# A change to a kernel

A Trainium2 kernel in raw Bass. Each change is traced through the code before it is run; then its result is given, and at the end why.

## The inputs

From the reference program:

~~~python
kernel_name = 'mk_recurrent_d2_jaxref_r4_09f4bf'
~~~

The reference program's inputs, by name, type and shape:

~~~text
L0_attn_x: float32 [4, 1024, 256]
L0_attn_h_filter: float32 [4, 256]
L0_attn_g_filter: float32 [4, 256]
L0_attn_h_synth: float32 [4, 256]
L0_attn_g_synth: float32 [4, 256]
L0_attn_norm_gamma: float32 [256]
L0_attn_norm_beta: float32 [256]
L0_ffn_w1_w: float32 [1024, 256]
L0_ffn_w1_s: float32 [1024]
L0_ffn_w2_w: float32 [1024, 256]
L0_ffn_w2_s: float32 [1024]
L0_ffn_h1_w: float32 [1024, 1024]
L0_ffn_h1_s: float32 [1024]
L0_ffn_h2_w: float32 [1024, 1024]
L0_ffn_h2_s: float32 [1024]
L0_ffn_w3_w: float32 [256, 1024]
L0_ffn_w3_s: float32 [256]
L1_attn_ln1_g: float32 [256]
L1_attn_ln1_b: float32 [256]
L1_attn_Wd: float32 [256, 256]
L1_attn_bd: float32 [256]
L1_attn_Wbc: float32 [32, 256]
L1_attn_bbc: float32 [32]
L1_attn_A_log: float32 [256, 16]
L1_attn_D: float32 [256]
L1_attn_ln2_g: float32 [256]
L1_attn_ln2_b: float32 [256]
L1_attn_W1: float32 [1024, 256]
L1_attn_b1: float32 [1024]
L1_attn_W2: float32 [256, 1024]
L1_attn_b2: float32 [256]
L1_ffn_norm_weight: float32 [256]
L1_ffn_gate_weight: bfloat16 [8, 256]
L1_ffn_gate_bias: bfloat16 [8]
L1_ffn_mlp1_weight: bfloat16 [8, 512, 256]
L1_ffn_mlp1_bias: bfloat16 [8, 512]
L1_ffn_mlp2_weight: bfloat16 [8, 256, 256]
L1_ffn_mlp2_bias: bfloat16 [8, 256]
~~~

## The kernel

This version passes the check below. Parts that the changes do not touch are left out, as marked.

~~~python
from contextlib import ExitStack
import concourse.bass as bass
from concourse import mybir
F32 = mybir.dt.float32
F32R = mybir.dt.float32r
F16 = mybir.dt.float16
BF16 = mybir.dt.bfloat16
ALU = mybir.AluOpType
ACT = mybir.ActivationFunctionType
AX_X = mybir.AxisListType.X
P = 128
B, L, D = 4, 1024, 256
KD = D // P
F = 1024
KF = F // P
N = 512
NC = L // N
NS = 16
# ... lines 19 to 27 left out
PACK = {}
# ... lines 29 to 40 left out
LB_STEPS = 3
# ... lines 42 to 48 stand in the diff
LAG = 2
# ... lines 50 to 60 stand in the diff
    @property
    def batch(self):
        return self.per * self.unit
# ... lines 64 to 66 left out
    def at(self, b, k):
        return (b + 1 + self.layer) * self.batch + k * self.unit
class Wave:
    def __init__(self, tag, place, at, y0, sqb, rsb, xr):
        half, quarter = N, N // 2
# ... lines 72 to 94 left out
def build(nc, a):
    ctx = ExitStack()
    with ctx:
# ... lines 98 to 109 left out
        gx = sb("gx", [P, KD, L], F32)
        x2 = sb("x2", [P, KD, L], F32)
# ... lines 112 to 133 left out
        eps = sb("eps", [P, 1], F32)
# ... lines 135 to 165 left out
        wave = Wave("", r1, 0, 43008, 33792, 18432, 38912)
# ... lines 167 to 177 left out
        rsm = r1("rsm", 45056, [P, N], F32)
        xrms = r1("xrms", 47104, [P, KD, N], F32)
        sq2 = r1("sq2", 40960, [P, KD, N], F32)
        rs3 = r1("rs3", 49152, [P, N], F32)
# ... lines 182 to 199 left out
        psy, psf = ps("psy"), ps("psf")
        psu = ctx.enter_context(nc.psum_tensor("psu", [P, 4, N], F32))
        psg, psb = psu[:, 0:2], psu[:, 2:4]
# ... lines 203 to 209 left out
        def chunk(t, c):
            return t[:, :, c * N:(c + 1) * N]
# ... lines 212 to 216 left out
        lf_bank = [psy[:, 0], psf[:, 0]]
# ... lines 218 to 225 left out
        signals_early, signals_late = [], []
        signals = signals_late
        layer = 0
        def sig(name, per, unit=1):
            s = Signal(ctx.enter_context(nc.semaphore(name)), layer, per, unit)
            signals.append(s)
            return s
        def one(name):
            return ctx.enter_context(nc.semaphore(name))
        packs_in = one("packs_in")
        w12_in = one("w12_in")
        h1_in = one("h1_in")
        h2_in = one("h2_in")
# ... lines 239 to 258 left out
        h_f = sig("h_f", NC * KF)
# ... lines 260 to 262 left out
        g1_f = sig("g1_f", NC * KF)
# ... lines 264 to 266 left out
        g2_f = sig("g2_f", NC * KF)
# ... lines 268 to 290 left out
        xr_in = sig("xr_in", NC, 16)
# ... lines 292 to 298 stand in the diff
        le_var = sig("le_var", NC)
# ... lines 300 to 322 left out
        lf_var = sig("lf_var", NC)
        lf_ln = sig("lf_ln", NC)
        lf_rstd = sig("lf_rstd", NC)
        lf_step = sig("lf_step", 2 * NC)
# ... lines 327 to 334 left out
        m_ms = sig("m_ms", NC)
        m_rms = sig("m_rms", NC)
        m_ln = sig("m_ln", NC)
# ... lines 338 to 347 left out
        Q = NC * NQ
        p1_mm = sig("p1_mm", Q)
        gmin_done = sig("gmin_done", Q)
        lin_done = sig("lin_done", Q)
        sg_done = sig("sg_done", Q)
        scaled = sig("scaled", Q)
        af_done = sig("af_done", Q)
# ... lines 355 to 359 left out
        moe_g = sig("moe_g", NC)
# ... lines 361 to 372 stand in the diff
        ends = [0]
# ... lines 374 to 382 stand in the diff
                      for task in range(3 * KF) for half in range(2)]
            return [(task, half) for at, task, half in starts if lo <= at < hi]
        @block.sync
        def _(sp):
            for s in signals_early + signals_late:
                sp.sem_inc(s.sem, s.start)
            def load_x(b, row):
                for c in range(NC):
                    sp.wait_ge(y_done.sem, y_done.at(b - 1, 1))
                    sp.dma_start(xn_chunk(c), a["x"][row][:, :, c * N:(c + 1) * N]).then_inc(x_in[c].sem, 16)
            def load_hidden(b):
                sp.wait_ge(head_done.sem, head_done.at(b, NC))
                sp.wait_ge(c_mm.sem, c_mm.at(b, NS))
                sp.dma_start(wf1[:], a["wf1"]).then_inc(wf1_in.sem, 16)
            def load_experts(b):
                sp.wait_ge(y_acc.sem, y_acc.at(b, NC * NS))
                sp.dma_start(mw1[:], a["mlp1_w"]).then_inc(mw_in.sem, 16)
                sp.dma_start(mw2[:], a["mlp2_w"]).then_inc(mw_in.sem, 16)
            def load_residual(b, row, w):
                for c in range(NC):
                    if w is wave:
                        sp.wait_ge(gate0.sem, gate0.at(b, NC))
                        sp.wait_ge(nf_done.sem, nf_done.at(b - 1, NC))
                    else:
# ... lines 407 to 416 stand in the diff
            sp.dma_start(gbias[:], a["gate_b"]).then_inc(packs_in, 16)
            load_x(0, 0)
            sp.wait_ge(h2_in, 16)
            sp.dma_start(wf2[:], a["wf2"]).then_inc(wl1_in, 16)
# ... lines 421 to 458 stand in the diff
            pool.dma_start(w2[:], a["w2"]).then_inc(w12_in, 16)
# ... lines 460 to 488 left out
            def ffn_task(b, c, task):
                kind, m = divmod(task, KF)
                k = c * KF + m
                if kind == 0:
                    pool.wait_ge(h_hi.sem, h_hi.at(b, k + 1))
                    pool.tensor_tensor(hp[:, 1, m], tf[:, m % 2], hp[:, 0, m], ALU.subtract)\
                        .then_inc(h_lo.sem, 1)
                elif kind == 2:
                    pool.wait_ge(g2_hi.sem, g2_hi.at(b, k + 1))
                    pool.tensor_tensor(g2p[:, m % 2, 1], tf[:, m % 2], g2p[:, m % 2, 0].bitcast(F32),
                                       ALU.subtract).then_inc(g2_lo.sem, 1)
# ... lines 500 to 544 left out
            def batch(b0, b1, last=False):
# ... lines 546 to 554 left out
                ahead = 0 if b0 is not None else b1
# ... lines 556 to 571 left out
                gated_out(b1, 1, ahead)
# ... lines 573 to 585 stand in the diff
            lo, hi = PACK["A_log"]
            act.activation(aneg[:], pk[:, lo:hi].rearrange("p (t n) -> p t n", t=KD), ACT.Exp)\
                .then_inc(act_const, 1)
            def split_input(b, c):
# ... lines 590 to 592 left out
                act.activation(xp[:, 0], xn_chunk(c), ACT.Copy).then_inc(li_hi.sem, 1)
# ... lines 594 to 606 left out
            def ffn_task(b, c, task):
                kind, m = divmod(task, KF)
# ... lines 609 to 653 left out
            def l0_gate(b, c):
                act.wait_ge(w3_mm.sem, w3_mm.at(b, (c + 1) * KF))
                act.wait_ge(y_acc.sem, y_acc.at(b - 1, (c + 1) * NS))
                for t in range(KD):
                    last = act.activation(gx[:, t, c * N:(c + 1) * N], psy[:, t], ACT.Silu,
                                          scale=col("w3_s", t))
                last.then_inc(gate0.sem, 1)
# ... lines 661 to 670 left out
            def lb_square(b, c, w):
                act.wait_ge(lb_cen.sem, lb_cen.at(b, c + 1))
                act.wait_ge(lb_var.sem, lb_var.at(b, c))
                act.activation(w.sqb[:], chunk(w.y0, c), ACT.Square).then_inc(lb_sq.sem, 1)
            def lb_root(b, c, w):
                act.wait_ge(lb_var.sem, lb_var.at(b, c + 1))
                act.wait_ge(lb_step.sem, lb_step.at(b, LB_STEPS * c))
# ... lines 678 to 687 stand in the diff
                    act.wait_ge(f2_mm.sem, f2_mm.at(b - 1, NC * KF))
# ... lines 689 to 691 left out
            def head_root(b, c):
# ... lines 693 to 697 left out
                act.activation(delta[c][:], delta[c][:], ACT.Exp, scale=-0.5).then_inc(le_rstd.sem, 1)
            def head_b16(b, c):
# ... lines 700 to 702 left out
            def softplus(b, c):
# ... lines 704 to 722 left out
            def lf_square(b, c, beside):
                act.wait_ge(lf_cen.sem, lf_cen.at(b, c + 1))
                if c == 0:
                    act.wait_ge(out_sent.sem, out_sent.at(b - 1, NC))
                    if beside:
                        act.wait_ge(h_f.sem, h_f.at(b + 1, NC * KF))
                else:
                    act.wait_ge(lf_var.sem, lf_var.at(b, c))
                act.activation(sq2[:], nrm[c][:], ACT.Square).then_inc(lf_sq.sem, 1)
            def lf_root(b, c):
                act.wait_ge(lf_var.sem, lf_var.at(b, c + 1))
                act.wait_ge(lf_step.sem, lf_step.at(b, 2 * c))
# ... lines 735 to 740 stand in the diff
# ... lines 741 to 745 left out
            def expert_square(b, c):
                if c == 0:
                    act.wait_ge(le_xb.sem, le_xb.at(b, NC))
                    act.wait_ge(lf_var.sem, lf_var.at(b, NC))
                else:
                    act.wait_ge(m_ms.sem, m_ms.at(b, c))
                act.activation(sqm[:], chunk(xb, c), ACT.Square).then_inc(m_sq.sem, 1)
            def expert_root(b, c):
                act.wait_ge(m_ms.sem, m_ms.at(b, c + 1))
                act.wait_ge(m_step.sem, m_step.at(b, c))
                act.activation(rsm[:], psg[:, 1], ACT.Ln, bias=eps[:]).then_inc(m_ln.sem, 1)
                act.wait_ge(m_ln.sem, m_ln.at(b, c + 1))
                act.activation(rsm[:], rsm[:], ACT.Exp, scale=-0.5).then_inc(m_rms.sem, 1)
# ... lines 759 to 765 left out
            def expert_high(b, r):
# ... lines 767 to 769 left out
                act.activation(ap2[r % NA][:, 0], gate[:, r % NG], ACT.Copy).then_inc(ahi_done.sem, 1)
            def expert_gate(b, c):
                act.wait_ge(moe_s.sem, moe_s.at(b, c + 1))
                if c >= 1:
                    act.wait_ge(out_m.sem, out_m.at(b, c))
                act.activation(gate1[:], sum16[:], ACT.Silu).then_inc(moe_g.sem, 1)
            def opening():
                for c in range(NC):
                    for n in range(NS):
                        if c == 0:
# ... lines 780 to 795 stand in the diff
# ... lines 796 to 799 left out
# ... lines 800 to 806 stand in the diff
            def batch(b0, b1, last=False):
                for c in range(NC):
# ... lines 809 to 811 left out
                    for n in range(NS):
# ... lines 813 to 819 left out
                        if b0 is not None and c == 0:
                            for at, piece in ((LI_SQ_AT, l0_square), (LI_VAR_AT, l0_std), (LI_SPLIT_AT, split_input)):
# ... lines 822 to 833 stand in the diff
                            if n == 7:
# ... lines 835 to 869 stand in the diff
# ... lines 870 to 872 left out
                        if b0 is not None:
                            for at, piece, c in ((2, lb_square, 0), (4, lb_root, 0), (8, lb_square, 1),
                                                 (10, lb_root, 1)):
# ... lines 876 to 882 stand in the diff
# ... lines 883 to 888 left out
                    expert_gate(b1, 1)
            act.wait_ge(dve_const, DVE_CONST)
            l0_square(0, 0)
# ... lines 892 to 904 stand in the diff
# ... lines 905 to 907 left out
            def l0_mean(b, c):
# ... lines 909 to 911 left out
                else:
                    pe.wait_ge(h_f.sem, h_f.at(b, c * KF))
# ... lines 914 to 917 left out
            def ffn_half(b, c, task, half):
                kind, m = divmod(task, KF)
                k = c * KF + m
                cols = slice(m * P, (m + 1) * P)
                if kind == 0:
                    bank = psf if m % 2 == 0 else psy
                    if half == 1:
                        pass
                    elif m == 0 and c == 0:
                        pe.wait_ge(scaled.sem, scaled.at(b - 2, Q))
# ... lines 928 to 933 stand in the diff
                    elif m == 1 and c == 0:
                        pe.wait_ge(lin_done.sem, lin_done.at(b - 2, Q))
                    elif m == 1:
                        pe.wait_ge(gate0.sem, gate0.at(b, c))
                    else:
                        pe.wait_ge(silu_a.sem, silu_a.at(b, k - 1))
                        pe.wait_ge(h_f.sem, h_f.at(b, k - 1))
# ... lines 941 to 949 left out
                if kind == 1:
# ... lines 951 to 973 stand in the diff
                pe.wait_ge(g2_lo.sem, g2_lo.at(b, k + 1))
                if k == 0:
                    pe.wait_ge(w3_in, 16)
                elif m == 0:
                    pe.wait_ge(lf_ln.sem, lf_ln.at(b - 1, 1))
                for t in range(KD):
                    for part in range(2):
                        last = pe.matmul(psy[:, t], w3[:, m, t * P:(t + 1) * P], g2p[:, m % 2, part],
                                         start=(m == 0 and part == 0), stop=(m == KF - 1 and part == 1))
                last.then_inc(w3_mm.sem, 1)
# ... lines 984 to 1063 left out
            def lf_average(b, c, beside):
                pe.wait_ge(y_acc.sem, y_acc.at(b, (c + 1) * NS))
                if c == 0:
                    pe.wait_ge(head_done.sem, head_done.at(b, NC))
                    if beside:
                        pe.wait_ge(h_f.sem, h_f.at(b + 1, NC * KF))
                elif beside:
                    pe.wait_ge(g2_f.sem, g2_f.at(b + 1, NC * KF))
                average(lf_bank[c], chunk(so, c)).then_inc(lf_mean.sem, 1)
# ... lines 1073 to 1164 left out
            def opening():
                for c in range(NC):
                    for n in range(NS):
# ... lines 1168 to 1170 left out
                                    piece(0, 1)
# ... lines 1172 to 1177 stand in the diff
                                piece(0, wave0)
                        if c == 1:
                            for at, piece, k in ((11, lb_average, 0), (12, lb_variance, 0), (13, lb_average, 1),
# ... lines 1181 to 1187 stand in the diff
                l0_var(1, 0)
            def batch(b0, b1, last=False):
                for c in range(NC):
                    for n in range(NS):
                        if b1 is not None:
                            spread_b(b1, c, n)
# ... lines 1194 to 1199 stand in the diff
                            for at, piece in ((LI_AT, l0_mean), (LI_VAR_AT, l0_var)):
# ... lines 1201 to 1207 left out
                        if b1 is not None and c == 1:
                            if n == 4:
                                lf_average(b1, 0, b0 is not None)
                            if n == 7:
                                lf_variance(b1, 0)
# ... lines 1213 to 1223 stand in the diff
                        if k == RMS_AT:
                            expert_mean(b1, 0)
                        if k == RMS1_AT:
# ... lines 1227 to 1234 left out
                        if k == TURN_AT:
                            expert_turn(b1, 0)
                        if k == TURN1_AT:
# ... lines 1238 to 1243 stand in the diff
                    expert_spread(b1, 0, ahead)
# ... lines 1245 to 1268 left out
            opening()
# ... lines 1270 to 1282 stand in the diff
            def const(ins):
# ... lines 1284 to 1300 left out
            for j, name in enumerate(("h_synth", "g_synth")):
                lo, hi = PACK[name]
# ... lines 1303 to 1346 left out
            def wavelets_and_attention(b, b1, w, beside=None):
# ... lines 1348 to 1370 left out
                def taps(name, t):
                    lo, _ = PACK[name]
# ... lines 1373 to 1385 left out
                half, quarter = L // 2, L // 4
                for buf, width in ((w.l1b, half), (w.h1b, half), (w.h2b, quarter), (w.low2, quarter), (w.low1, half)):
                    for side in (0, width + 1):
# ... lines 1389 to 1403 stand in the diff
                step(dve.tensor_reduce(w.zs[:], w.q0[:], AX_X, ALU.add))
                settle(0)
# ... lines 1406 to 1417 stand in the diff
                settle(0)
                step(dve.reciprocal(w.rden[:], w.rden[:]))
# ... lines 1420 to 1454 left out
            def lb_scale(b, c, w):
                dve.wait_ge(lb_rstd.sem, lb_rstd.at(b, c + 1))
                dve.tensor_tensor(chunk(w.y0, c), chunk(w.y0, c), both(w.rsb[:]), ALU.mult).then_inc(lb_step.sem, 1)
                dve.wait_ge(lb_step.sem, lb_step.at(b, LB_STEPS * c + 1))
                for t in range(KD):
                    part = w.y0[:, t, c * N:(c + 1) * N]
                    dve.tensor_scalar(part, part, col("gamma", t), col("beta", t), ALU.mult, ALU.add)\
                        .then_inc(lb_step.sem, 1)
# ... lines 1463 to 1469 stand in the diff
                dve.wait_ge(le_step.sem, le_step.at(b, LE_STEPS * c + at))
            def head_norm(b, c):
                dve.wait_ge(le_rstd.sem, le_rstd.at(b, c + 1))
                if c == 0:
                    dve.wait_ge(x2n.sem, x2n.at(b, NC))
# ... lines 1475 to 1495 left out
            def head_softplus(b, c):
                dve.wait_ge(z_ln.sem, z_ln.at(b, c + 1))
                head_step(b, c, 9, dve.scalar_tensor_tensor(delta[c][:], zt[:], 0.0, delta[c][:],
# ... lines 1499 to 1505 stand in the diff
                head_step(b, c, LE_STEPS, last)
                dve.tensor_tensor(chunk(so, c), delta[c][:], xn1[c], ALU.mult).then_inc(head_done.sem, 1)
# ... lines 1508 to 1532 left out
            def lf_center(b, c):
                dve.wait_ge(lf_mean.sem, lf_mean.at(b, c + 1))
                if c == 0:
                    dve.wait_ge(da_done.sem, da_done.at(b, NS))
                else:
                    dve.wait_ge(da_done.sem, da_done.at(b, NC * NS))
                dve.tensor_tensor(nrm[c][:], chunk(so, c), both(lf_bank[c]), ALU.subtract)\
                    .then_inc(lf_cen.sem, 1)
            def lf_scale(b, c):
                dve.wait_ge(lf_rstd.sem, lf_rstd.at(b, c + 1))
                dve.tensor_tensor(nrm[c][:], nrm[c][:], both(rs3[:]), ALU.mult).then_inc(lf_step.sem, 1)
                dve.wait_ge(lf_step.sem, lf_step.at(b, 2 * c + 1))
                for t in range(KD):
                    last = dve.tensor_scalar(nrm[c][:, t], nrm[c][:, t], col("ln2_g", t), col("ln2_b", t),
                                             ALU.mult, ALU.add)
                last.then_inc(lf_step.sem, 1)
            def block_out(b, c):
                dve.wait_ge(f2_mm.sem, f2_mm.at(b, (c + 1) * KF))
                for t in range(KD):
                    part = so[:, t, c * N:(c + 1) * N]
                    last = dve.scalar_tensor_tensor(part, psb[:, t], col("b2", t), part, ALU.add, ALU.add)
                last.then_inc(block_done.sem, 1)
            def expert_norm(b, c):
                dve.wait_ge(m_rms.sem, m_rms.at(b, c + 1))
                dve.wait_ge(nf_done.sem, nf_done.at(b, c))
                dve.tensor_tensor(xrms[:], chunk(xb, c), both(rsm[:]), ALU.mult).then_inc(m_step.sem, 1)
                dve.wait_ge(m_step.sem, m_step.at(b, c + 1))
# ... lines 1560 to 1572 stand in the diff
                for largest, chosen in ((gm1, first), (gm2, second)):
                    step(dve.tensor_reduce(largest[:], lg[:], AX_X, ALU.max))
                    step(dve.tensor_tensor(gtmp[:], lg[:], last8(largest[:]), ALU.is_equal))
                    step(dve.tensor_tensor(gtmp[:], gtmp[:], rank[:], ALU.mult))
                    step(dve.tensor_reduce(gix[:], gtmp[:], AX_X, ALU.max))
                    step(dve.tensor_tensor(chosen[:], gtmp[:], last8(gix[:]), ALU.is_equal))
# ... lines 1579 to 1584 stand in the diff
                step(dve.tensor_scalar(gw1[:], gw1[:], A_UP, None, ALU.mult))
                step(dve.tensor_tensor(gw2[:], gex[:], gw1[:], ALU.mult))
# ... lines 1587 to 1589 left out
                step(dve.tensor_scalar(comb[:, :, 0:E], comb[:, :, E:2 * E], 1.0 / ALPHA, None, ALU.mult))
                high, middle, low = (combs[:, :, part:part + 2 * E] for part in (0, 64, 96))
# ... lines 1592 to 1598 stand in the diff
                dve.wait_ge(cs_done.sem, cs_done.at(b, c))
                dve.tensor_copy(cs[:, c], psg[:, 1]).then_inc(cs_done.sem, 1)
            def expert_clip(b, r):
                e, t = divmod(r % NQ, KD)
                bank = psy if r % 2 == 0 else psg
                dve.wait_ge(p1_mm.sem, p1_mm.at(b, r + 1))
                if r >= NG:
                    dve.wait_ge(alo_done.sem, alo_done.at(b, r - NG + 1))
                dve.tensor_scalar(gate[:, r % NG], bank[:, 0], mbias[:, e, 0, t:t + 1], LIMIT,
                                  ALU.add, ALU.min).then_inc(gmin_done.sem, 1)
# ... lines 1609 to 1612 left out
            def expert_scale(b, r):
# ... lines 1614 to 1616 left out
                dve.scalar_tensor_tensor(lin[r % NL][:], lin[r % NL][:], lin_one[:, e, t:t + 1],
                                         psf[:, 0], ALU.add, ALU.mult).then_inc(scaled.sem, 1)
            def expert_sum(b, c):
# ... lines 1620 to 1622 left out
                dve.wait_ge(moe_r.sem, moe_r.at(b, c + 1))
# ... lines 1624 to 1632 stand in the diff
                def second_chunk(n):
# ... lines 1634 to 1647 left out
                l0_scale(1, 0)
# ... lines 1649 to 1655 stand in the diff
                            if task < KF:
                                ffn_task(b0, c, task)
# ... lines 1658 to 1678 left out
                                    piece(b1, 1)
# ... lines 1680 to 1694 stand in the diff
                if b1 is not None:
# ... lines 1696 to 1718 left out
                    expert_sum(b1, 1)
# ... lines 1720 to 1732 stand in the diff
# ... lines 1733 to 1782 left out
~~~

## The check

Each version is built for the chip and then run in the instruction-level simulator with its race detector on. The run must end, and the outputs must be finite and agree with the reference within bounds. A version can fail by a data race, a semaphore race, a deadlock, NaN or inf, wrong values, a read of memory that it has not written, or a refusal by the build. The simulator fills memory that was never written with NaN and refuses most reads of bytes that still belong to an earlier tile. The race detector takes semaphore waits and drains, with what follows from them, as order. Queue order serves between TensorE's matmuls and transposes, except in the row-tile case below; on another engine it does not order a compute instruction's write after an earlier compute instruction's read, whatever the distance. It also counts as data races, when nothing orders them, two engines on one PSUM bank and 32-partition quadrant, reads included; two matmuls from different row tiles of one tiling mode into one bank and quadrant; and two Pool instructions in which different Q7 cores both read or both write the same 16 partitions, the cores being counted from each operand's start partition. A wait on an engine's compute instruction covers its earlier compute instructions. Most reads of SBUF or PSUM bytes last written under another tensor's name are refused, padding included.

## Change 1, to the kernel above

~~~diff
--- before.py
+++ after.py
@@ -42,7 +42,7 @@
 LE_STEPS = 10
 HEAD_STEPS = 3
 LE_PARTS = HEAD_STEPS + 1
-GATE_STEPS = 24
+CHOICE_STEPS, GATE_STEPS = 13, 24
 NJ = L // P
 NQ = E * KD
 NG, NL, NA = 6, 4, 5
@@ -50,11 +50,12 @@
 LAG_DOWN = 5
 OUT_LAG = 6
 LATE_AT = NQ + OUT_LAG + 6
-GATE0_AT = 0
 NEXT_AT, NEXT_CENTER_AT, NEXT_SQ_AT, NEXT_VAR_AT, NEXT_STD_AT, NEXT_SCALE_AT, NEXT_SPLIT_AT, NEXT_LOW_AT = \
     26, 27, 28, 30, 31, 32, 33, 33
 LI_AT, LI_SQ_AT, LI_VAR_AT, LI_SCALE_AT, LI_SPLIT_AT, LI_LOW_AT = 4, 5, 6, 7, 8, 9
-LF_VAR_AT, RMS_AT, RMS1_AT, LOGITS_AT, ATTN_AT, NUM_AT, TURN_AT, TURN1_AT = 2, 3, 4, 6, 7, 8, 9, 11
+LF_MEAN_AT, LF_VAR_AT, RMS_AT, RMS1_AT, ATTN_AT, LOGITS_AT, NUM_AT, EXP_AT, TURN_AT, TURN1_AT = 1, 3, 4, 6, 7, 8, 9, 10, 11, 12
+PAIRED = (((0, 0), (0, 1), (0, 2), (0, 3)), ((1, 0), (1, 1), (1, 2), (1, 3)),
+          ((0, 4), (1, 4), (0, 5), (1, 5)), ((0, 6), (0, 7), (1, 6), (1, 7)))
 class Signal:
     def __init__(self, sem, layer, per, unit=1):
         self.sem, self.layer, self.per, self.unit = sem, layer, per, unit
@@ -292,7 +293,7 @@
         gy = sig("gy", NC)
         x2n = sig("x2n", NC)
         layer = 1
-        le_copy = sig("le_copy", NC)
+        le_copy = [sig(f"le_copy{c}", 1, 16) for c in range(NC)]
         le_mean = sig("le_mean", NC)
         le_cen = sig("le_cen", NC)
         le_sq = sig("le_sq", NC)
@@ -361,12 +362,6 @@
         out_m = sig("out_m", NC)
         out_ready = sig("out_ready", NC)
         out_sent = sig("out_sent", NC, 16)
-        arrived = one("arrived")
-        released = {e: one(f"released_{e}") for e in ("pool", "act", "pe", "dve")}
-        def next_turn(engine, name):
-            engine.sem_inc(arrived, 1)
-            engine.wait_ge(released[name], 1)
-            engine.sem_inc(released[name], -1)
         block = ctx.enter_context(nc.Block())
         def xn_chunk(c):
             return xn[:, :, 1 + c * N:1 + (c + 1) * N]
@@ -374,9 +369,18 @@
         for products in (4 * KD, 2 * KF, 2 * KF + 2 * KD):
             for _ in range(KF):
                 ends.append(ends[-1] + products)
+        due = list(ends)
+        for task in (KF, KF + 1, 2 * KF, 2 * KF + 1):
+            due[task] += 12
         def tasks(step):
             lo, hi = (ends[-1] * s / NS for s in (step, step + 1))
-            return [task for task in range(3 * KF) if lo <= ends[task] < hi]
+            return [task for task in range(3 * KF) if lo <= due[task] < hi]
+        over = ends[1:]
+        over[KF], over[2 * KF] = due[KF + 1], due[2 * KF + 1]
+        last_high = ends[KF] * NS // ends[-1]
+        def ended(step):
+            lo, hi = (ends[-1] * s / NS for s in (step, step + 1))
+            return [task for task in range(2 * KF) if lo <= over[task] < hi]
         def halves(step, late):
             lo, hi = (ends[-1] * s / (2 * NS) for s in (2 * step + late, 2 * step + late + 1))
             starts = [(ends[task] + half * (2 * KD if task < KF else KF), task, half)
@@ -407,10 +411,16 @@
                         sp.wait_ge(y_done.sem, y_done.at(b, 1))
                     sp.wait_ge(x2n.sem, x2n.at(b, c))
                     sp.dma_start(w.xr[:], a["x"][row][:, :, c * N:(c + 1) * N]).then_inc(xr_in.sem, 16)
-            def store_out(b, row):
+            def copy_residual(b, c):
+                sp.wait_ge(x2n.sem, x2n.at(b, c + 1))
+                sp.wait_ge(out_ready.sem, out_ready.at(b - 1, c + 1))
+                sp.dma_start(chunk(x2, c), chunk(gx, c)).then_inc(le_copy[c].sem, 16)
+            def store_out(b, row, ahead):
                 for c in range(NC):
                     sp.wait_ge(out_ready.sem, out_ready.at(b, c + 1))
                     sp.dma_start(a["out"][row][:, :, c * N:(c + 1) * N], outc[:]).then_inc(out_sent.sem, 16)
+                    if ahead:
+                        copy_residual(b + 1, c)
             sp.dma_start(pk[:], a["pack"]).then_inc(packs_in, 16)
             sp.dma_start(mbias16[:], a["mlp1_b"]).then_inc(packs_in, 16)
             sp.dma_start(wgate[:], a["gate_w"]).then_inc(packs_in, 16)
@@ -421,38 +431,23 @@
             sp.dma_start(wd[:], a["wd"]).then_inc(wl1_in, 16)
             for half in range(2):
                 sp.dma_start(wbc[:, :, half * 64:half * 64 + 64], a["wbc"]).then_inc(wl1_in, 16)
-            def turn(row, last=False):
-                load_hidden(-1)
-                load_experts(-1)
-                load_residual(0, row, wave)
-                if not last:
-                    load_x(1, row + 1)
-                sp.wait_ge(p1_mm.sem, p1_mm.at(-1, 1))
-                sp.wait_ge(sg_done.sem, sg_done.at(-1, 1))
-                sp.wait_ge(gmin_done.sem, gmin_done.at(-1, 1))
-                sp.wait_ge(af_done.sem, af_done.at(-1, 1))
-                for s in signals_early:
-                    sp.sem_inc(s.sem, -s.batch)
-                store_out(-1, row - 1)
-            def take_down(group):
-                sp.wait_ge(arrived, len(released))
-                sp.sem_inc(arrived, -len(released))
-                for s in group:
-                    sp.sem_inc(s.sem, -s.batch)
-                for s in released.values():
-                    sp.sem_inc(s, 1)
+            def turn(row):
+                load_hidden(row - 1)
+                load_experts(row - 1)
+                load_residual(row, row, wave)
+                if row + 1 < B:
+                    load_x(row + 1, row + 1)
+                store_out(row - 1, row - 1, True)
             load_residual(0, 0, wave0)
+            copy_residual(0, 0)
             load_x(1, 1)
-            take_down(signals_early + signals_late)
-            with sp.Fori(0, B - 2) as i:
-                turn(i + 1)
-                take_down(signals_late)
-            turn(B - 1, last=True)
-            take_down(signals_late)
-            load_hidden(-1)
-            load_experts(-1)
-            store_out(-1, B - 1)
-            sp.wait_ge(out_sent.sem, out_sent.at(-1, NC))
+            copy_residual(0, 1)
+            for row in range(1, B):
+                turn(row)
+            load_hidden(B - 1)
+            load_experts(B - 1)
+            store_out(B - 1, B - 1, False)
+            sp.wait_ge(out_sent.sem, out_sent.at(B - 1, NC))
         @block.gpsimd
         def _(pool):
             pool.dma_start(w1[:], a["w1"]).then_inc(w12_in, 16)
@@ -573,13 +568,9 @@
                 expert_out(b1, 1)
             l0_low(0, 0)
             opening()
-            next_turn(pool, "pool")
-            with pool.Fori(0, B - 2):
-                batch(0, -1)
-                next_turn(pool, "pool")
-            batch(0, -1, last=True)
-            next_turn(pool, "pool")
-            batch(None, -1)
+            for row in range(1, B):
+                batch(row, row - 1, last=row == B - 1)
+            batch(None, B - 1)
         @block.scalar
         def _(act):
             act.wait_ge(packs_in, 16 * 4)
@@ -678,10 +669,6 @@
                 act.activation(w.rsb[:], lb_bank(w), ACT.Ln, bias=eps[:]).then_inc(lb_ln.sem, 1)
                 act.wait_ge(lb_ln.sem, lb_ln.at(b, c + 1))
                 act.activation(w.rsb[:], w.rsb[:], ACT.Exp, scale=-0.5).then_inc(lb_rstd.sem, 1)
-            def head_copy(b, c):
-                act.wait_ge(x2n.sem, x2n.at(b, c + 1))
-                act.wait_ge(out_ready.sem, out_ready.at(b - 1, c + 1))
-                act.activation(chunk(x2, c), chunk(gx, c), ACT.Copy).then_inc(le_copy.sem, 1)
             def head_square(b, c):
                 act.wait_ge(le_cen.sem, le_cen.at(b, c + 1))
                 if c == 0:
@@ -735,6 +722,16 @@
                 act.activation(rs3[:], lf_bank[c], ACT.Ln, bias=eps[:]).then_inc(lf_ln.sem, 1)
                 act.wait_ge(lf_ln.sem, lf_ln.at(b, c + 1))
                 act.activation(rs3[:], rs3[:], ACT.Exp, scale=-0.5).then_inc(lf_rstd.sem, 1)
+            def hidden_roots(b):
+                act.wait_ge(lf_var.sem, lf_var.at(b, NC))
+                act.wait_ge(lf_step.sem, lf_step.at(b, 2))
+                act.activation(rs3[:], lf_bank[1], ACT.Ln, bias=eps[:]).then_inc(lf_ln.sem, 1)
+                act.wait_ge(m_ms.sem, m_ms.at(b, 1))
+                act.activation(rsm[:], psg[:, 1], ACT.Ln, bias=eps[:]).then_inc(m_ln.sem, 1)
+                act.wait_ge(lf_ln.sem, lf_ln.at(b, NC))
+                act.activation(rs3[:], rs3[:], ACT.Exp, scale=-0.5).then_inc(lf_rstd.sem, 1)
+                act.wait_ge(m_ln.sem, m_ln.at(b, 1))
+                act.activation(rsm[:], rsm[:], ACT.Exp, scale=-0.5).then_inc(m_rms.sem, 1)
             def hidden1(b, c, m):
                 k = c * KF + m
                 act.wait_ge(f1_mm.sem, f1_mm.at(b, k + 1))
@@ -780,16 +777,16 @@
                             for at, piece in ((LI_SQ_AT, l0_square), (LI_VAR_AT, l0_std), (LI_SPLIT_AT, split_input)):
                                 if n == at:
                                     piece(0, 1)
-                        if c == 1 and n == GATE0_AT:
-                            l0_gate(0, 0)
                         for task in tasks(n):
-                            if task == KF:
-                                ffn_high(0, c, task - 1)
                             ffn_task(0, c, task)
+                            if (c, task) == (1, 0):
+                                l0_gate(0, 0)
                             if 1 <= task < KF:
                                 ffn_high(0, c, task - 1)
                             elif task >= KF:
                                 ffn_high(0, c, task)
+                        if n == last_high:
+                            ffn_high(0, c, KF - 1)
                         if c == 0 and n == NS - 1:
                             q_expo(0, wave0)
                         if c == 1:
@@ -800,7 +797,7 @@
                             if n == 0:
                                 turn_copy(0, wave0)
                 l0_gate(0, 1)
-                for piece in (head_square, head_root, softplus, head_copy, head_b16):
+                for piece in (head_square, head_root, softplus, head_b16):
                     piece(0, 0)
                 for piece in (l0_square, l0_std, split_input):
                     piece(1, 0)
@@ -822,12 +819,10 @@
                                 if n == at:
                                     piece(b0, 1)
                         if b1 is not None and c == 0:
-                            for at, piece in ((4, head_copy), (6, head_square), (7, head_root),
+                            for at, piece in ((6, head_square), (7, head_root),
                                               (9, head_b16), (12, softplus)):
                                 if n == at:
                                     piece(b1, 1)
-                        if b0 is not None and c == 1 and n == GATE0_AT:
-                            l0_gate(b0, 0)
                         if b1 is not None and c == 1:
                             if n == 6:
                                 lf_square(b1, 0, b0 is not None)
@@ -835,35 +830,36 @@
                                 lf_root(b1, 0)
                         if b0 is not None:
                             for task in tasks(n):
-                                if task == KF:
-                                    ffn_high(b0, c, task - 1)
                                 ffn_task(b0, c, task)
+                                if (c, task) == (1, 0):
+                                    l0_gate(b0, 0)
                                 if 1 <= task < KF:
                                     ffn_high(b0, c, task - 1)
                                 elif task >= KF:
                                     ffn_high(b0, c, task)
+                            if n == last_high:
+                                ffn_high(b0, c, KF - 1)
                         if b1 is not None and c == 0 and n == NS - 2:
                             decay(b1, NS)
                             decay(b1, NS + 1)
-                if b1 is not None:
-                    lf_square(b1, 1, b0 is not None)
                 if b0 is not None:
                     l0_gate(b0, 1)
                 for k in range(NC * KF):
                     if k == LF_VAR_AT:
-                        lf_root(b1, 1)
                         expert_square(b1, 0)
                     if k == RMS_AT:
-                        expert_root(b1, 0)
+                        hidden_roots(b1)
                         expert_square(b1, 1)
                     if k == RMS1_AT:
                         expert_root(b1, 1)
                     if b0 is not None and k == ATTN_AT:
                         q_expo(b0, wave)
                         turn_copy(b0, wave)
-                    if k == NUM_AT:
+                    if k == EXP_AT:
                         gate_exp(b1)
                     hidden1(b1, *divmod(k, KF))
+                    if k == LF_MEAN_AT:
+                        lf_square(b1, 1, b0 is not None)
                 if b1 is not None:
                     for r in range(Q + LAG):
                         if r < Q:
@@ -876,7 +872,7 @@
                                 if r == at:
                                     piece(b0, c, wave)
                             for at, piece in ((13, head_square), (16, head_root), (23, softplus),
-                                              (LATE_AT, head_copy), (LATE_AT, head_b16)):
+                                              (LATE_AT, head_b16)):
                                 if r == at:
                                     piece(b0, 0)
                         if b0 is not None and not last:
@@ -892,13 +888,9 @@
             l0_std(0, 0)
             split_input(0, 0)
             opening()
-            next_turn(act, "act")
-            with act.Fori(0, B - 2):
-                batch(0, -1)
-                next_turn(act, "act")
-            batch(0, -1, last=True)
-            next_turn(act, "act")
-            batch(None, -1)
+            for row in range(1, B):
+                batch(row, row - 1, last=row == B - 1)
+            batch(None, B - 1)
         @block.tensor
         def _(pe):
             def average(out, rhs):
@@ -928,6 +920,8 @@
                     if half == 1:
                         pass
                     elif m == 0:
+                        if c >= 1:
+                            pe.wait_ge(g2_f.sem, g2_f.at(b, c * KF))
                         pe.wait_ge(w12_in, 32)
                         pe.wait_ge(li_lo.sem, li_lo.at(b, c + 1))
                         pe.wait_ge(li_ln.sem, li_ln.at(b, c + 1))
@@ -951,23 +945,30 @@
                     src, w, mm, free, parts = hp, h1w, g1_mm, g1_f, (h_hi, h_lo)
                 else:
                     src, w, mm, free, parts = g1p, h2w, g2_mm, g2_f, (g1_hi, g1_lo)
-                if half == 1:
-                    pass
-                elif m >= 2:
+                if m < 2:
+                    before = h_f if kind == 1 else g1_f
+                    if (m, half) == (0, 0):
+                        pe.wait_ge(*((h1_in, 16) if kind == 1 else (h2_in, 16)))
+                        pe.wait_ge(before.sem, before.at(b, c * KF + KF - 1))
+                    elif (m, half) == (0, 1) and kind == 2:
+                        pe.wait_ge(before.sem, before.at(b, c * KF + KF))
+                    for out, t in PAIRED[2 * m + half]:
+                        for part in range(2):
+                            pe.wait_ge(parts[part].sem, parts[part].at(b, c * KF + t + 1))
+                            last = pe.matmul(psf[:, out], w[:, t, out * P:(out + 1) * P], src[:, part, t],
+                                             start=(t == 0 and part == 0), stop=(t == KF - 1 and part == 1))
+                        if t == KF - 1:
+                            last.then_inc(mm.sem, 1)
+                    return
+                if half == 0:
                     pe.wait_ge(free.sem, free.at(b, k - 1))
-                elif m == 0:
-                    pe.wait_ge(*((h1_in, 16) if kind == 1 else (h2_in, 16)))
-                    before = h_f if kind == 1 else g1_f
-                    pe.wait_ge(before.sem, before.at(b, c * KF + KF - 1))
                 for t in range(KF):
-                    if m == 0:
-                        pe.wait_ge(parts[half].sem, parts[half].at(b, c * KF + t + 1))
                     last = pe.matmul(psf[:, m % 2], w[:, t, cols], src[:, half, t],
                                      start=(t == 0 and half == 0), stop=(t == KF - 1 and half == 1))
                 if half == 1:
                     last.then_inc(mm.sem, 1)
-                    if kind == 2 and m >= 1:
-                        project(b, c, m - 1)
+                    if kind == 2:
+                        project(b, c, m - 2)
             def project(b, c, m):
                 k = c * KF + m
                 pe.wait_ge(g2_hi.sem, g2_hi.at(b, k + 1))
@@ -1172,6 +1173,9 @@
                         for late in range(2):
                             for task, half in halves(n, late):
                                 ffn_half(0, c, task, half)
+                                if (c, task, half) == (1, 0, 1):
+                                    project(0, 0, KF - 2)
+                                    project(0, 0, KF - 1)
                         for at, piece in (((0, NS - 1), attention_turn), ((1, 0), attention_kv),
                                           ((1, 1), attention_num)):
                             if (c, n) == at:
@@ -1181,7 +1185,8 @@
                                                  (13, lb_variance, 1)):
                                 if n == at:
                                     piece(0, k, wave0)
-                    project(0, c, KF - 1)
+                project(0, 1, KF - 2)
+                project(0, 1, KF - 1)
                 for piece in (head_mean, head_var, head_delta0, head_delta1, head_bc):
                     piece(0, 0)
                 l0_mean(1, 0)
@@ -1194,6 +1199,9 @@
                         if b0 is not None:
                             for task, half in halves(n, 0):
                                 ffn_half(b0, c, task, half)
+                                if (c, task, half) == (1, 0, 1):
+                                    project(b0, 0, KF - 2)
+                                    project(b0, 0, KF - 1)
                         if b1 is not None:
                             spread_c(b1, c, n)
                         if b0 is not None and c == 0:
@@ -1213,11 +1221,11 @@
                         if b0 is not None:
                             for task, half in halves(n, 1):
                                 ffn_half(b0, c, task, half)
-                    if b0 is not None:
-                        project(b0, c, KF - 1)
+                if b0 is not None:
+                    project(b0, 1, KF - 2)
+                    project(b0, 1, KF - 1)
                 ahead = 0 if b0 is not None else b1
                 if b1 is not None:
-                    lf_average(b1, 1, b0 is not None)
                     for k in range(NC * KF + 1):
                         if k == LF_VAR_AT:
                             lf_variance(b1, 1)
@@ -1238,6 +1246,8 @@
                             expert_turn(b1, 1)
                         if k < NC * KF:
                             hidden1(b1, *divmod(k, KF), b0 is not None)
+                        if k == LF_MEAN_AT:
+                            lf_average(b1, 1, b0 is not None)
                         if k >= 1:
                             hidden2(b1, *divmod(k - 1, KF))
                 if b1 is not None:
@@ -1270,13 +1280,9 @@
             pe.wait_ge(wl1_in, 64)
             pe.wait_ge(packs_in, 64)
             pe.wait_ge(b2_in, 48)
-            next_turn(pe, "pe")
-            with pe.Fori(0, B - 2):
-                batch(0, -1)
-                next_turn(pe, "pe")
-            batch(0, -1, last=True)
-            next_turn(pe, "pe")
-            batch(None, -1)
+            for row in range(1, B):
+                batch(row, row - 1, last=row == B - 1)
+            batch(None, B - 1)
         @block.vector
         def _(dve):
             k = 0
@@ -1389,15 +1395,16 @@
                         step(dve.memset(buf[:, :, side:side + 1], 0.0))
                 for t in range(KD):
                     analysis(xn, L, lambda t: w.l1b[:, t, 1:half + 1], lambda t: w.h1b[:, t, 1:half + 1], [t])
-                    if b1 is not None and t == 0:
-                        lf_scale(b1, 1)
                 if b1 is not None:
-                    expert_norm(b1, 0)
-                    expert_norm(b1, 1)
+                    lf_center(b1, 1)
                 settle(0)
                 analysis(w.l1b, half, lambda t: w.l2[:, t, :], lambda t: w.h2b[:, t, 1:quarter + 1])
                 settle(0)
                 dve.tensor_scalar(w.qe[:], w.l2[:], 0.0, None, ALU.min).then_inc(q_min.sem, 1)
+                if b1 is not None:
+                    lf_scale(b1, 1)
+                    expert_norm(b1, 0)
+                    expert_norm(b1, 1)
                 dve.wait_ge(q_exp.sem, q_exp.at(b, 1))
                 dve.scalar_tensor_tensor(w.q0[:], w.l2[:], 0.0, w.qe[:], ALU.max, ALU.add).then_inc(q_done.sem, 1)
                 dve.wait_ge(q_done.sem, q_done.at(b, 1))
@@ -1406,12 +1413,14 @@
                 for t in range(KD):
                     step(dve.tensor_scalar(w.zm[:, t], headmask[:], w.zs[:, t:t + 1], None, ALU.mult))
                 if b1 is not None:
-                    expert_gate(b1)
+                    expert_choice(b1)
                 dve.wait_ge(kv_mm.sem, kv_mm.at(b, 1))
                 settle(0)
                 dve.tensor_tensor(w.kvm[:], kv_bank(w)[:, 0:KD * P].rearrange("p (t n) -> p t n", t=KD),
                                   headmask[:].rearrange("p (o n) -> p o n", o=1).broadcast_to([P, KD, P]),
                                   ALU.mult).then_inc(kv_masked.sem, 1)
+                if b1 is not None:
+                    expert_weights(b1)
                 dve.wait_ge(num_mm.sem, num_mm.at(b, 1))
                 step(dve.tensor_scalar(w.rden[:], (psf if w is wave else psg)[:, 1].rearrange("p (t n) -> p t n", t=KD), ATTN_EPS,
                                        None, ALU.add))
@@ -1463,7 +1472,7 @@
             def head_center(b, c):
                 dve.wait_ge(le_mean.sem, le_mean.at(b, c + 1))
                 if c == 1:
-                    dve.wait_ge(le_copy.sem, le_copy.at(b, c + 1))
+                    dve.wait_ge(le_copy[c].sem, le_copy[c].at(b, 1))
                 dve.tensor_tensor(xc[c], chunk(gx, c), both(hb[c]), ALU.subtract).then_inc(le_cen.sem, 1)
             def head_step(b, c, at, ins):
                 ins.then_inc(le_step.sem, 1)
@@ -1499,7 +1508,7 @@
                                                             ALU.max, ALU.add))
             def head_late(b, c):
                 dve.wait_ge(le_xb.sem, le_xb.at(b, c + 1))
-                dve.wait_ge(le_copy.sem, le_copy.at(b, c + 1))
+                dve.wait_ge(le_copy[c].sem, le_copy[c].at(b, 1))
                 for t in range(KD):
                     last = dve.scalar_tensor_tensor(gx[:, t, c * N:(c + 1) * N], xn1[c][:, t], col("D", t),
                                                     xc[c][:, t], ALU.mult, ALU.add)
@@ -1560,13 +1569,15 @@
                 for t in range(KD):
                     last = dve.tensor_scalar(nf[:, c, t], xrms[:, t], col("norm_w", t), None, ALU.mult)
                 last.then_inc(nf_done.sem, 1)
-            def expert_gate(b):
-                at = 0
+            def gate_steps(b, at):
                 def step(ins):
                     nonlocal at
                     at += 1
                     ins.then_inc(gate_step.sem, 1)
                     dve.wait_ge(gate_step.sem, gate_step.at(b, at))
+                return step
+            def expert_choice(b):
+                step = gate_steps(b, 0)
                 dve.wait_ge(gate_mm.sem, gate_mm.at(b, 1))
                 step(dve.tensor_copy(lg16[:], psg[:, 1, 0:NJ * E].rearrange("p (j e) -> p j e", e=E)))
                 step(dve.tensor_copy(lg[:], lg16[:]))
@@ -1579,6 +1590,8 @@
                     if chosen is first:
                         step(dve.scalar_tensor_tensor(lg[:], first[:], -3e38, lg[:], ALU.mult, ALU.add))
                 dve.tensor_tensor(gex[:], gm2[:], gm1[:], ALU.subtract).then_inc(gate_d.sem, 1)
+            def expert_weights(b):
+                step = gate_steps(b, CHOICE_STEPS)
                 dve.wait_ge(gate_e.sem, gate_e.at(b, 1))
                 step(dve.tensor_scalar(gw1[:], gex[:], 1.0, None, ALU.add))
                 step(dve.reciprocal(gw1[:], gw1[:]))
@@ -1592,7 +1605,6 @@
                 step(dve.tensor_copy(high, comb[:]))
                 step(dve.tensor_tensor(comb[:], comb[:], high, ALU.subtract))
                 step(dve.tensor_copy(middle, comb[:]))
-                assert at == GATE_STEPS
                 dve.tensor_tensor(low, comb[:], middle, ALU.subtract).then_inc(comb_done.sem, 1)
             def expert_parts(b, c):
                 dve.wait_ge(comb_t.sem, comb_t.at(b, c + 1))
@@ -1624,9 +1636,8 @@
                 dve.tensor_tensor(sum16[:], chunk(xb, c), sum16[:], ALU.add).then_inc(moe_s.sem, 1)
             def opening():
                 for n in range(NS):
-                    for task in tasks(n):
-                        if 1 <= task <= 2 * KF:
-                            ffn_task(0, 0, task - 1)
+                    for task in ended(n):
+                        ffn_task(0, 0, task)
                     for at, piece in ((LI_AT, l0_center), (LI_SCALE_AT, l0_scale)):
                         if n == at:
                             piece(0, 1)
@@ -1649,7 +1660,7 @@
             def batch(b0, b1, last=False):
                 for c in range(NC):
                     for n in range(NS):
-                        late = [t - 1 for t in tasks(n) if t >= 1] if b0 is not None else []
+                        late = ended(n) if b0 is not None else []
                         if b1 is not None:
                             state_input(b1, c, n)
                         for task in late[:1]:
@@ -1680,15 +1691,15 @@
                         for i, task in enumerate(late):
                             if i >= 2 or task >= KF:
                                 ffn_task(b0, c, task)
-                if b1 is not None:
-                    lf_center(b1, 1)
                 if b0 is not None:
                     wavelets_and_attention(b0, b1, wave)
                 else:
+                    lf_center(b1, 1)
                     lf_scale(b1, 1)
                     expert_norm(b1, 0)
                     expert_norm(b1, 1)
-                    expert_gate(b1)
+                    expert_choice(b1)
+                    expert_weights(b1)
                     block_out(b1, 0)
                     expert_parts(b1, 0)
                     expert_parts(b1, 1)
@@ -1720,13 +1731,9 @@
             l0_center(0, 0)
             l0_scale(0, 0)
             opening()
-            next_turn(dve, "dve")
-            with dve.Fori(0, B - 2):
-                batch(0, -1)
-                next_turn(dve, "dve")
-            batch(0, -1, last=True)
-            next_turn(dve, "dve")
-            batch(None, -1)
+            for row in range(1, B):
+                batch(row, row - 1, last=row == B - 1)
+            batch(None, B - 1)
 _NAMES = ("x", "pack", "w1", "w2", "h1", "h2", "w3", "wd", "wbc", "wf1", "wf2", "mlp1_w", "mlp1_b", "mlp2_w",
           "mlp2_b", "gate_w", "gate_b")
 def kernel(**inputs):
~~~

### Trace

1. Hunks in order.
- Constants: `CHOICE_STEPS` is added, `GATE0_AT` goes, and the late positions move (`LF_MEAN_AT`=1, `LF_VAR_AT`=3, `RMS_AT`=4, `LOGITS_AT`=8, `EXP_AT`=10, `TURN_AT`=11). `PAIRED` is new.
- `le_copy` becomes two DMA semaphores. `arrived`, `released` and `next_turn` go.
- `due`, `over`, `ended` and `last_high` place FFN tasks.
- SP: `copy_residual` by DMA (gx to x2), unrolled turns, no take-down.
- Pool, ACT, PE and DVE: `Fori` with `batch(0, -1)` becomes `batch(row, row - 1)`.
- ACT: `head_copy` goes, `hidden_roots` is added, `l0_gate`, `lf_square` and `ffn_high` move.
- PE: paired order in psf, `project` lags by two, `lf_average` moves.
- DVE: `lf_center`, `lf_scale` and `expert_norm` move, the gate is split, and `ended` is used.

2. Does `PAIRED` cover each product once? Out 0 gets t 0-3, 4, 5, 6, 7. Out 1 gets 0-3, 4, 5, 6, 7. Both have start at (t=0, part=0) and stop at (t=7, part=1). psf[:, 0] and psf[:, 1] are separate 2 KiB banks, so interleaved groups do not clear each other's bits; the Trainium skill's PSUM page confines the clear to one bank. Closed.

3. Are the psf banks free? Kind 1 waits for `h_f` at 7, which covers kind 0 tasks 0..6; task 7 used psy. Kind 2 waits for `g1_f` 7 before out 0 and 8 before out 1, and g1 task 7 was in psf[:, 1]. Kind 0 at c=1 adds `g2_f.at(b, c * KF)`, eight frees. Closed.

4. Can the two-task lag of `project` block? At m=2 PE waits for `g2_f` at k-1, so g2 task 0 is freed, then runs `project(0)`. The last two projects of chunk 0 come after task 0 half 1 of chunk 1. Kind 0 m=1 waits for `gate0.at(b, 1)`, and ACT issues `l0_gate` after task 0; PE has issued both projects by then. psy is written only afterwards. Closed.

5. Task times: KD=2, KF=8, ends reach 64, 192 and 352, and a step is 22 wide. due[8]=76 is step 3, due[9]=92 step 4, due[16]=204 step 9, due[17]=224 step 10. g1 task 0 finishes with task 9 half 1, whose start is 88, step 4 early. ACT therefore meets it one step before PE. Before the change ACT met task 8 in step 2 and PE finished it at 72, step 3 early: the same distance. `last_high` = 64*16//352 = 2, and task 7 (56) is in step 2, so `ffn_high(7)` follows it. DVE over[8]=92 is step 4, after ACT's position. No cycle appears in the printed lines.

6. Does the SP queue lock? `load_residual` for c=1 already waits for `x2n.at(b, 1)`, so `copy_residual(row, 0)` finds it met. `copy_residual(row, 1)` waits for x2n 2 and out_ready 2 of row-1; `load_hidden(row)` comes after it and needs head_done, which needs that copy. The order is producer before consumer. In the opening, `copy_residual(0, 1)` sits behind `load_x(1, 1)`, which needs only `y_done` of batch 0. Closed.

7. Is the copy safe? The DMA has full increments of 16 on a semaphore per chunk, so two in flight do not share one. `head_center` c=1 and `head_late` wait for it. x2's old readers are covered by `out_ready.at(b - 1, c + 1)`. The next gx write is `l0_gate`, after `y_acc` of the batch, hence after `head_late`. Closed.

8. Semaphore values with unrolled rows: `at(b, k)` is `(b + 1 + layer) * batch + k * unit`. Row 1, layer 1, `le_copy`: 48+16=64. Starts plus three increments of 16 keep pace if start is `at(0, 0)`; the line is left out, but take-down by one batch agrees with it. Closed as far as printed.

9. Overlays in r1: rs3 at 49152..51200 lies inside xrms 47104..51200. `hidden_roots` finishes rs3, `lf_scale` reads it and waits for `lf_step` at 2c+1, then `expert_norm` writes xrms. Ordered. sq2 (40960..45056) meets xr (38912..43008); xr's load waits for `nf_done` of both chunks, which follows `lf_var`. Closed.

10. Gate split: `expert_choice` steps are copy 2, then five per choice for two choices, plus the lg update: 13. It agrees with `CHOICE_STEPS`. ACT `gate_exp` at k=10 follows logits at 8 and num at 9. DVE reaches `kvm` before `expert_weights`, so PE's num is not held by the exponential. Closed.

11. Does every batch index follow the unrolled row? `ahead = 0 if b0 is not None else b1` stands unchanged in Pool and in PE. Before, b0 was 0 whenever it was not None, so `ahead` named the batch in progress. Now b0 is 1, 2, 3 and `ahead` stays 0. It goes to `gated_out(b1, 1, ahead)` on Pool and `expert_spread(b1, 0, ahead)` on PE.

12. What does this do? Take a signal at `at(ahead, k)`, layer 0, batch S. Row 1 should wait for 2S+k, but now waits for S+k, which batch 0 met long ago. In row 3 it is two further batches stale. Such a wait holds nothing back. It cannot deadlock, since it is only weaker. It drops the order between the work of b0 (attention or wave buffers, psf and psg) and the overwrite by b1's expert stage.

13. Could another wait imply it? On PE, DVE work on combs comes after part of the attention. `expert_weights` sits before the read of psf[:, 1] into `rden`, so `comb_done` alone does not cover that read. The bodies of `expert_spread` and `gated_out` are left out, so which bytes are exposed is not visible and cover by another wait stays possible.

14. Weighing: the pairing, the task times, the residual DMA and the gate split close on printed lines. The one index that no longer follows its batch is `ahead`. If a wait uses it, that wait is already met in each of rows 1 to 3, and the race detector would find an unordered access first met in `batch(1, 0)`. The forecast is a data race, with a fair chance that other waits cover the order.

Verdict before the run: it fails with a data race (chance of passing: 40 in 100).

### Result

The version passed the check. It also gave the right result on a Trainium2 chip.

## Why change 1 passed

A near version failed with a semaphore race:

~~~text
SemaphoreRace: DVE (I-11711) waits for semaphore $158 le_copy >= 80, which can be met by SP (I-268) (incremented it to 80) and also by SP (I-275) (incremented it to 96): on hardware the wait may pass after either.
~~~

From that version to this one:

~~~diff
--- before.py
+++ after.py
@@ -294,5 +294,5 @@
         x2n = sig("x2n", NC)
         layer = 1
-        le_copy = sig("le_copy", NC, 16)
+        le_copy = [sig(f"le_copy{c}", 1, 16) for c in range(NC)]
         le_mean = sig("le_mean", NC)
         le_cen = sig("le_cen", NC)
@@ -415,5 +415,5 @@
                 sp.wait_ge(x2n.sem, x2n.at(b, c + 1))
                 sp.wait_ge(out_ready.sem, out_ready.at(b - 1, c + 1))
-                sp.dma_start(chunk(x2, c), chunk(gx, c)).then_inc(le_copy.sem, 16)
+                sp.dma_start(chunk(x2, c), chunk(gx, c)).then_inc(le_copy[c].sem, 16)
             def store_out(b, row, ahead):
                 for c in range(NC):
@@ -1473,5 +1473,5 @@
                 dve.wait_ge(le_mean.sem, le_mean.at(b, c + 1))
                 if c == 1:
-                    dve.wait_ge(le_copy.sem, le_copy.at(b, c + 1))
+                    dve.wait_ge(le_copy[c].sem, le_copy[c].at(b, 1))
                 dve.tensor_tensor(xc[c], chunk(gx, c), both(hb[c]), ALU.subtract).then_inc(le_cen.sem, 1)
             def head_step(b, c, at, ins):
@@ -1509,5 +1509,5 @@
             def head_late(b, c):
                 dve.wait_ge(le_xb.sem, le_xb.at(b, c + 1))
-                dve.wait_ge(le_copy.sem, le_copy.at(b, c + 1))
+                dve.wait_ge(le_copy[c].sem, le_copy[c].at(b, 1))
                 for t in range(KD):
                     last = dve.scalar_tensor_tensor(gx[:, t, c * N:(c + 1) * N], xn1[c][:, t], col("D", t),
~~~

The easiest place to break is the residual copy, moved from ACT's `head_copy` to the SP-issued DMA `copy_residual`. Both copies of batch 0 can be in flight: the second waits on `x2n` and `out_ready`, never on the first.

In the near version they shared `le_copy`, with 2 × 16 = 32 per batch. For batch 0, `le_copy.at(0, 1)` is 2 × 32 + 16 = 80, and only `head_late` waits with c = 0. SP I-268 brings the semaphore to 80 and I-275 to 96. The message says the wait may pass after either. The Trainium skill's DMA page gives the mechanism: each DMA's increments come from engines that finish independently, so the second copy's early increments can fill the first's count. `head_late` would then overwrite a `gx` chunk still being copied.

The line that prevents this is `le_copy = [sig(f"le_copy{c}", 1, 16) for c in range(NC)]`. Each chunk has its own count, and `le_copy[c].at(b, 1)` is met only by that chunk's full 16. The same chunk's next copy waits for `out_ready.at(b - 1, c + 1)`, so it likely follows the earlier wait; the `out_ready` chain is left out. Before the change ACT produced both increments, each on completion of a compute instruction in a strict FIFO queue, so no DMA completions mixed.

The trace in hindsight. Steps 12 and 14 went wrong. Step 11 rightly saw that `ahead = 0 if b0 is not None else b1` keeps 0 for rows 1 to 3. Step 12 then stated that this "drops the order" without a printed wait that uses `ahead`, and step 14 turned that into a data race. Step 13 had already noted that other waits might cover it. A stale target proves a data race only when two accesses are left unordered, and no such pair was named; the printed lines supported suspicion only. The detector found no race; why the index is harmless is not shown. The passing version still has that line.

Step 7 found the decisive rule, that two DMAs in flight must not share a semaphore when a wait counts only one of them, but ranked it below the guess. It also named `l0_gate` as the next `gx` write; for chunk 0 the first write after the copy is `head_late`'s own, which is why `head_late` must wait for that copy. Step 8 miscounted: `le_copy[c].at(0, 0)` is 2 × 16 = 32, and row 1's 64 is reached by two increments of 16, for rows 0 and 1, not three.

To carry over. When a copy moves from a compute engine to DMA, check whether two of its DMAs can be in flight on one semaphore while a wait counts only one of them, and give each such slot its own. Do not forecast a data race from a stale wait index until the two unordered accesses can be named.
